# A change to a kernel

A Trainium2 kernel in raw Bass. Each change is traced through the code before it is run; then its result is given, and at the end why.

## The inputs

The reference program's inputs, by name, type and shape:

~~~text
x: float32 [12500, 64]
src: int32 [212500]
dst: int32 [212500]
edge_attr_32: float32 [212500, 32]
L0_gnn_W: float32 [64, 64]
L0_gnn_att_src: float32 [4, 16]
L0_gnn_att_dst: float32 [4, 16]
L0_gnn_bias: float32 [64]
L0_gnn_gamma: float32 [64]
L0_gnn_beta: float32 [64]
L1_gnn_Ws: float32 [3, 64, 64]
L1_gnn_bs: float32 [3, 64]
L1_gnn_W_out: float32 [64, 64]
L1_gnn_b_out: float32 [64]
L2_gnn_W1: float32 [5, 64, 128]
L2_gnn_b1: float32 [5, 128]
L2_gnn_W2: float32 [5, 128, 64]
L2_gnn_b2: float32 [5, 64]
L2_gnn_We1: float32 [5, 32, 64]
L2_gnn_be1: float32 [5, 64]
L2_gnn_We2: float32 [5, 64, 64]
L2_gnn_be2: float32 [5, 64]
L2_gnn_res_w: float32 [5]
L2_gnn_dot_scale: float32 [5]
L2_gnn_ln_g: float32 [5, 64]
L2_gnn_ln_b: float32 [5, 64]
L3_gnn_W: float32 [64, 64]
L3_gnn_gamma: float32 [64]
L3_gnn_beta: float32 [64]
~~~

## The kernel

This version passes the check below. Parts that the changes do not touch are left out, as marked.

~~~python
import concourse.bass as bass
from concourse import mybir
from collections import namedtuple
from contextlib import ExitStack
F32 = mybir.dt.float32
BF16 = mybir.dt.bfloat16
I32 = mybir.dt.int32
F8 = mybir.dt.float8e4
ALU = mybir.AluOpType
ACT = mybir.ActivationFunctionType
AX = mybir.AxisListType
P = 128
G = 8
# ... lines 14 to 68 left out
        self.semaphore, self.count = semaphore, 0
# ... lines 70 to 72 left out
def build(nc, L, src_idx, dst_tiles, dst_groups, x_in, attr, l0_params, l1_params, l2_params,
# ... lines 74 to 82 left out
    with ctx:
# ... lines 84 to 259 left out
        s_turn = sem("s_turn")
        s_idx = [sem(f"s_idx{u}") for u in range(U)]
        s_rows = [sem(f"s_rows{u}") for u in range(U)]
# ... lines 263 to 403 left out
        before = small[:, at:at + P]
# ... lines 405 to 582 left out
        def index_loads(sp, indices, after_rows=None, beside=None):
            for u in range(U):
                sp.dma_start(idx_buf[:, u, :], of_group(indices, u)).then_inc(s_idx[u], 16)
            def body(g, i, u, ahead):
                if beside:
                    beside(g, i, u)
                sp.wait_ge(s_rows[u], (i + 1) * (16 * G))
# ... lines 590 to 594 left out
        def gather(pool, source, slot_rows, wait_free):
            with pool.Fori(0, ITER) as i:
                for u in range(U):
                    pool.wait_ge(s_idx[u], (i + 1) * 16)
                    wait_free(pool, i * U + u, i, u)
                    pool.sem_inc(s_turn, 1)
                    for t in range(G):
# ... lines 602 to 604 left out
                        ).then_inc(s_rows[u], 16)
# ... lines 606 to 615 left out
        def make_onehot(dve, g, to, iota_bank, op=ALU.is_equal):
# ... lines 617 to 686 left out
        def strip_pass(block):
            @block.sync
            def _(sp):
# ... lines 690 to 697 left out
                def strip(s, i, h):
                    for k in range(CHUNKS):
                        sp.wait_ge(s_chunk_used, s * CHUNKS + (k + 1))
                        sp.sem_inc(s_turn, 1)
                        sp.dma_start(hot_words[:, k, :], strip_slice(s + 1, k)).then_inc(s_chunk[k], 16)
                with sp.Fori(0, (NS - 3) // 2) as i:
                    for h in range(2):
                        for n in range(2):
                            u = 2 * h + n
                            sp.wait_ge(s_rows[u], (i + 1) * (16 * G))
                            sp.sem_inc(s_turn, 1)
# ... lines 709 to 713 left out
            def _(pool):
                with pool.Fori(0, FARG // U) as i:
                    for u in range(U):
                        pool.wait_ge(s_idx[u], (i + 1) * 16)
                        pool.wait_ge(s_sum, i * U + (u + 1))
                        pool.sem_inc(s_turn, 1)
                        for t in range(G):
# ... lines 721 to 723 left out
                            ).then_inc(s_rows[u], 16)
# ... lines 725 to 734 left out
            def _(pe):
                N = CHUNKS * OPS
                pe.sem_inc(s_sum, U)
                def expand(s, n):
                    k, q = divmod(n, OPS)
                    if q == 0:
                        pe.wait_ge(s_chunk[k], (s + 1) * 16)
                        pe.sem_inc(s_turn, 1)
# ... lines 743 to 747 left out
                def aggregate(s, n, h):
# ... lines 749 to 752 left out
                    pe.sem_inc(s_turn, 1)
# ... lines 754 to 762 left out
                def far_group(g, i, u):
                    pe.wait_ge(s_rows[u], (i + 1) * (16 * G))
# ... lines 765 to 863 left out
        for counts, by in ((op_of, OPS_A_TURN), (filled_of, FILLED_A_TURN), (own_of, ADDS_A_TURN), (adds_of, ADDS_A_TURN)):
# ... lines 865 to 868 left out
        def work(i, pos, tail=False):
            if pos >= (TAIL if tail else TURN + TURN):
                return None
            if not tail:
                i, pos = i + pos // TURN, pos % TURN
            h, k, f = (REST if tail else CYCLE)[pos]
            m = pos + (TURN * (HS // 2) if tail else 0)
            turns = 0 if tail else i
            def count(counts, by):
                return turns * by + counts[m] if m in counts else None
            common = dict(n=i * TURN + pos, begins=isinstance(i, int) and i * TURN + pos == 0, side=pos % 2, op=count(op_of, OPS_A_TURN),
                          ring=op_of[m] % 2, own=count(own_of, ADDS_A_TURN), adds=count(adds_of, ADDS_A_TURN), added=added_of.get(m, 0),
                          follows_near=is_near(m - 1))
            if f is None:
                c = h * CHUNKS + k
                return Work(near=True, s=i * 2 + h, k=k, g=None, u=None, round=None, tiles=CELLS, slot=c % 2, attr=c % 2,
                            loads=i * CHUNKS + (c // 2 + 1), filled=count(filled_of, FILLED_A_TURN), **common)
            per = 2 * (CHUNKS - 1)
            return Work(near=False, s=None, k=None, g=i * per + f, u=f % U, round=i * (per // U) + (f // U + 1), tiles=G, slot=f % 2,
                        attr=2 + f % 2, loads=i * (per // 2) + (f // 2 + 1), filled=None, **common)
        def pair_of_banks(n):
            return banks[:, n % 2 * 2:n % 2 * 2 + 2, :].rearrange("p b e -> p (b e)")
        def hybrid_pass(block):
            w1, b1 = COLS["l2"](params, "We1"), COLS["l2"](params, "be1")
            w2 = COLS["l2"](params, "We2")
            @block.sync
            def _(sp):
                first = sp.value_load(slice_i[0:1, 0:1], min_val=0, max_val=NG - HF)
                sp.sem_inc(s_slice, 1)
                def indices(g, u):
                    sp.dma_start(idx_buf[:, u, :], of_group(src_idx, first + g)).then_inc(s_idx[u], 16)
                def far_attributes(g, slot):
                    sp.dma_start(attr_buf[:, 2 + slot, :, :].rearrange("p a e -> p (a e)"), of_group(attr, first + g)).then_inc(s_attr[2 + slot], 16)
                def cell_attributes(s, k, slot):
                    sp.dma_start(attr_buf[:, slot, :, :].rearrange("p a e -> p (a e)"),
                                 cell_attr[bass.ds(s, 1), :, k * 2 * P:(k + 1) * 2 * P].rearrange("o p e -> (o p) e")).then_inc(s_attr[slot], 16)
                def hot_chunk(s, k):
                    sp.dma_start(hot_words[:, k, :], strip_slice(s, k)).then_inc(s_chunk[k], 16)
                cell_attributes(0, 0, 0)
                far_attributes(0, 0)
                hot_chunk(0, 0)
                cell_attributes(0, 1, 1)
                far_attributes(1, 1)
                for u in range(U):
                    indices(u, u)
                for k in range(1, CHUNKS):
                    hot_chunk(0, k)
                def next_attributes(w):
                    sp.wait_ge(s_hid, w.n + 1)
                    sp.sem_inc(s_turn, 1)
                    if w.near:
                        k = w.k + 2
                        cell_attributes(w.s + k // CHUNKS, k % CHUNKS, w.slot)
                    else:
                        far_attributes(w.g + 2, w.slot)
                def turn(w, w_ahead, last):
                    if w_ahead and not (last and (w_ahead.k + 2 >= CHUNKS if w_ahead.near else w_ahead.g + 2 >= HF)):
                        next_attributes(w_ahead)
                    if last:
                        return
                    if w.near:
                        sp.wait_ge(s_added, w.n + (1 + AHEAD))
                        sp.sem_inc(s_turn, 1)
                        hot_chunk(w.s + 1, w.k)
                    else:
                        sp.wait_ge(s_rows[w.u], w.round * (16 * G))
                        sp.sem_inc(s_turn, 1)
                        indices(w.g + U, w.u)
                for pos in range(3):
                    next_attributes(work(0, pos))
                with sp.Fori(0, HS // 2) as i:
                    for pos in range(TURN):
                        turn(work(i, pos), work(i, pos + 3), False)
                for pos in range(TAIL):
                    turn(work(HS // 2, pos, True), work(HS // 2, pos + 3, True), True)
            @block.gpsimd
            def _(pool):
                with pool.Fori(0, HF // U) as i:
                    for u in range(U):
                        pool.wait_ge(s_idx[u], (i + 1) * 16)
                        pool.wait_ge(s_msg, i * U + (u + 1))
                        pool.sem_inc(s_turn, 1)
                        for t in range(G):
                            pool.indirect_dma_start(
                                out=edge_rows[:, u, t, :], out_offset=None, in_=table,
                                in_offset=bass.IndirectOffsetOnAxis(ap=idx_buf[:, u, t:t + 1], axis=0),
                            ).then_inc(s_rows[u], 16)
            @block.scalar
            def _(act):
                act.sem_inc(s_edge, 2)
                def copy_hidden(w):
                    act.wait_ge(s_hid, w.n + 1)
                    act.wait_ge(s_edge, w.n + 1)
                    act.activation(hidden[:, w.side, :], bank[4], ACT.Identity, bias=b1).then_inc(s_act_hid, 1)
                def high_part(w):
                    act.wait_ge(s_mult, w.n + 1)
                    act.wait_ge(s_added, w.n + (AHEAD - 1))
                    act.activation(sent[:, w.side, 0:w.tiles, 0:D], products[:, w.side, 0:w.tiles, :], ACT.Copy).then_inc(s_high, 1)
                def middle_part(w):
                    act.wait_ge(s_left, w.n + 1)
                    act.activation(sent[:, w.side, 0:w.tiles, D:2 * D], products[:, w.side, 0:w.tiles, :], ACT.Copy).then_inc(s_middle, 1)
                def turn(w_next, w_ahead):
                    if w_next:
                        high_part(w_next)
                    if w_ahead:
                        copy_hidden(w_ahead)
                    if w_next:
                        middle_part(w_next)
                copy_hidden(work(0, 0))
                copy_hidden(work(0, 1))
                turn(work(0, 0), work(0, 2))
                with act.Fori(0, HS // 2) as i:
                    for pos in range(TURN):
                        turn(work(i, pos + 1), work(i, pos + 3))
                for pos in range(TAIL):
                    turn(work(HS // 2, pos + 1, True), work(HS // 2, pos + 3, True))
            @block.tensor
            def _(pe):
                def hidden_layer(w):
                    pe.wait_ge(s_attr[w.attr], w.loads * 16)
                    if not w.begins:
                        pe.wait_ge(s_act_hid, w.n)
                    for pair in range(2):
                        ins = pe.matmul(bank[4][:, pair * 2 * P:(pair + 1) * 2 * P], w1[:, pair * P:(pair + 1) * P],
                                        attr_buf[:, w.attr, :, :].rearrange("p a e -> p (a e)"), start=True, stop=True)
                    ins.then_inc(s_hid, 1)
                def edge_features(w):
                    pe.wait_ge(s_leaky, w.n + 1)
                    if not w.begins:
                        pe.wait_ge(s_mult, w.n)
                    pe.matmul(bank[5], ones_bf, bias_parts.unsqueeze(1).broadcast_to([P, G, D]), start=True, stop=False)
                    for half in range(2):
                        for pair in range(2):
                            t, at = 4 * half + 2 * pair, (2 * pair + half) * P
                            ins = pe.matmul(bank[5][:, t * D:(t + 2) * D], hidden[:, w.side, at:at + P], w2,
                                            start=False, stop=(half == 1 and pair == 1))
                    ins.then_inc(s_edge, 1)
                def expand(w):
                    pe.wait_ge(s_chunk[w.k], w.s * 16 + 16)
                    pe.sem_inc(s_turn, 1)
                    for part, cells in enumerate((range(0, 4), range(4, CELLS))):
                        pe.wait_ge(s_free, w.op + (part + 1))
                        pe.sem_inc(s_turn, 1)
                        to = pair_of_banks(w.ring + part)
                        for j in cells:
                            for side in range(2):
                                ins = pe.matmul(to[:, j % 4 * 2 * P:j % 4 * 2 * P + 3 * D], hot_buf[:, w.k, j, side * P:(side + 1) * P],
                                                table_parts[:, 2 * (w.k * CELLS + j) + side, :], start=(side == 0), stop=(side == 1))
                        ins.then_inc(s_fill, 1)
                def add_up(w):
                    pe.wait_ge(s_message, w.n + 3)
                    if w.near:
                        if w.k == 0:
                            pe.wait_ge(s_strip, w.s + 1)
                        pe.sem_inc(s_turn, 1)
                        for j in range(CELLS):
                            for half in range(2):
                                ins = pe.matmul(bank[6][:, half * 3 * D:(half + 1) * 3 * D],
                                                hot_buf[:, w.k, j, (2 + half) * P:(3 + half) * P], sent[:, w.side, j, :],
                                                start=(w.k == 0 and j == 0 and half == 0), stop=(w.k == CHUNKS - 1 and j == CELLS - 1),
                                                skip_group_check=True)
                    else:
                        pe.wait_ge(s_hot, w.g + 1)
                        pe.wait_ge(s_free, w.op + 1)
                        for t in range(G):
                            ins = pe.matmul(pair_of_banks(w.ring)[:, 0:3 * D], group_hot[:, w.slot, t, :], sent[:, w.side, t, :],
                                            start=(t == 0), stop=(t == G - 1))
                    ins.then_inc(s_added, 1)
                def turn(w, w_later, w_ahead):
                    if w_ahead:
# ... lines 1039 to 1055 left out
            def _(dve):
# ... lines 1057 to 1080 left out
                def multiply(w):
# ... lines 1082 to 1087 left out
                    else:
                        dve.wait_ge(s_rows[w.u], w.round * (16 * G))
# ... lines 1090 to 1183 left out
        def max_pass(block):
# ... lines 1185 to 1203 left out
            def _(dve):
# ... lines 1205 to 1208 left out
                def split(g, i, u, n):
# ... lines 1210 to 1212 left out
                    if n == 0:
                        dve.wait_ge(s_rows[u], (i + 1) * (16 * G))
# ... lines 1215 to 1299 left out
        def attention_pass(block):
# ... lines 1301 to 1325 left out
            def _(pool):
                def record(n, slot):
                    pool.wait_ge(s_tr_sb, n + 2)
                    pool.wait_ge(s_split, n * 2 + 2)
                    pool.sem_inc(s_turn, 1)
                    for t in range(G):
                        pool.indirect_dma_start(
                            out=records, out_offset=bass.IndirectOffsetOnAxis(ap=idx_buf[:, slot, t:t + 1], axis=0),
                            in_=record_buf[slot][:, t, :], in_offset=None).then_inc(s_rows[slot], 16)
# ... lines 1335 to 1339 left out
                for slot in range(3):
                    pool.wait_ge(s_rows[slot], (THIRDS + (slot > 0)) * 16 * G)
            @block.scalar
            def _(act):
# ... lines 1344 to 1363 left out
                def record(n, slot, used):
                    act.wait_ge(s_tr, n + 4)
                    if used is not None:
                        act.wait_ge(s_rows[slot], used * (16 * G))
# ... lines 1368 to 1371 left out
            def _(dve):
# ... lines 1373 to 1436 left out
                def record(n, slot, used):
                    if used is not None:
                        dve.wait_ge(s_rows[slot], used * (16 * G))
# ... lines 1440 to 1488 left out
        def bring_chunks(block, x, summed=False, clear=False):
            @block.gpsimd
            def _(pool):
                def body(i):
                    if summed:
                        pool.wait_ge(s_ln_sum, i * 2 + 2)
                    for slot in range(2):
                        c = i * 2 + slot
                        pool.wait_ge(s_chunk_t, c + 1)
                        pool.sem_inc(s_turn, 1)
# ... lines 1499 to 1552 left out
        def layer_norm(dve, then, n, x, to, gamma=None, beta=None, signal=None, before=0):
# ... lines 1554 to 1572 left out
        def layer_norm_root(act, n, before=0):
# ... lines 1574 to 1627 left out
        def store_spans(sp, to, source, takes=1):
# ... lines 1629 to 1719 left out
        with nc.Block() as block:
# ... lines 1721 to 1723 left out
            def _(sp):
# ... lines 1725 to 1729 left out
                def strip(s, i, u, more):
                    for k in range(CHUNKS):
                        sp.wait_ge(s_hot_t_sb, s * (2 * CHUNKS) + (2 * k + 4))
                        sp.sem_inc(s_turn, 1)
                        sp.wait_ge(s_dst, s * CHUNKS + (k + 1))
                        sp.sem_inc(s_turn, 1)
# ... lines 1736 to 1738 left out
                        sp.sem_inc(s_turn, 1)
                        sp.dma_start(cell_attr[bass.ds(s, 1), :, k * 2 * P:(k + 1) * 2 * P].rearrange("o p e -> (o p) e"),
                                     attr_buf[:, (u + k) % 2, :, :].rearrange("p a e -> p (a e)")).then_inc(s_spill[(u + k) % 2], 16)
                    if more:
                        sp.wait_ge(s_chunk_x, s * CHUNKS + CHUNKS)
                        sp.sem_inc(s_turn, 1)
# ... lines 1745 to 1757 left out
            def _(pool):
                pool.iota(numbers_256, pattern=[[1, 2 * P]], base=0, channel_multiplier=0,
                          allow_small_or_imprecise_dtypes=True).then_inc(s_pool, 1)
                def strip(s, i, u, last):
                    pool.wait_ge(s_attr[u], (i + 1) * 16)
                    for k in range(CHUNKS):
                        pool.wait_ge(s_tr, s * CHUNKS + (k + 1))
                        pool.sem_inc(s_turn, 1)
# ... lines 1766 to 1769 left out
            def _(dve):
# ... lines 1771 to 1774 left out
                def strip(s, i, u, last):
                    dve.wait_ge(s_attr[u], (i + 1) * 16)
                    for k in range(CHUNKS):
# ... lines 1778 to 1782 left out
                        dve.sem_inc(s_turn, 1)
# ... lines 1784 to 1819 left out
            def _(act):
# ... lines 1821 to 1826 left out
                def strip(s, i, u, last):
                    for k in range(CHUNKS):
                        for part, tiles in enumerate((slice(0, 4), slice(4, 7))):
# ... lines 1830 to 1832 left out
                            act.sem_inc(s_turn, 1)
# ... lines 1834 to 2015 left out
        def between_layers(block, layer):
# ... lines 2017 to 2079 left out
            def _(pool):
                def gamma(j):
                    pool.wait_ge(s_ln_var, j * 4 + 4)
                    pool.sem_inc(s_turn, 1)
                    pool.tensor_tensor(span_of(tmp, j), span_of(tmp, j), over_blocks(ln_g[:, :], D, S), ALU.mult).then_inc(s_scaled, 1)
                def beta(j):
# ... lines 2086 to 2088 left out
                    pool.sem_inc(s_turn, 1)
# ... lines 2090 to 2222 left out
        with nc.Block() as block:
# ... lines 2224 to 2234 left out
            def _(dve):
# ... lines 2236 to 2252 left out
                layer_norm(dve, then, 1, whole(acc), x_outer[:, :, :], signal=s_turn, before=1)
            @block.sync
            def _(sp):
                stores = 0
                for k, q in enumerate(PIECES):
                    sp.wait_ge(s_turn, k + 1)
# ... lines 2259 to 2332 left out
~~~

## The check

Each version is built for the chip and then run in the instruction-level simulator with its race detector on. The run must end, and the outputs must be finite and agree with the reference within bounds. A version can fail by a data race, a semaphore race, a deadlock, NaN or inf, wrong values, a read of memory that it has not written, or a refusal by the build. The simulator fills memory that was never written with NaN and refuses most reads of bytes that still belong to an earlier tile.

## Change 1, to the kernel above

~~~diff
--- before.py
+++ after.py
@@ -949,6 +949,9 @@
                         pool.wait_ge(s_msg, i * U + (u + 1))
                         pool.sem_inc(s_turn, 1)
                         for t in range(G):
+                            if t >= 2:
+                                pool.wait_ge(s_rows[u], i * (16 * G) + (t - 1) * 16)
+                                pool.sem_inc(s_turn, 1)
                             pool.indirect_dma_start(
                                 out=edge_rows[:, u, t, :], out_offset=None, in_=table,
                                 in_offset=bass.IndirectOffsetOnAxis(ap=idx_buf[:, u, t:t + 1], axis=0),
~~~

### Trace

1. The diff has one hunk, in the `hybrid_pass` gpsimd block. Inside `for t in range(G)`, for t >= 2, it adds `pool.wait_ge(s_rows[u], i * (16 * G) + (t - 1) * 16)` and `pool.sem_inc(s_turn, 1)` ahead of the indirect gather. It touches semaphores `s_rows[u]` (a new waiter, new thresholds) and `s_turn` (more increments). No buffer, shape or index changes.

2. Arithmetic of the wait. G = 8, so each trip adds 8 × 16 = 128 to `s_rows[u]`. For i = 0: t = 2 waits for 16, t = 3 for 32, t = 7 for 96. For i = 1: t = 2 waits for 144, t = 7 for 224. At t, the gathers of this trip already issued are 0..t-1, worth up to t × 16. The threshold (t-1) × 16 is one gather less, so the intent is "all but the newest gather have landed".

3. Can the wait hang? At t = 2 of trip i the semaphore will eventually reach 128i + 32, and the wait asks for 128i + 16. At t = 7 it reaches 128i + 112 against 128i + 96. All needed gathers precede the wait on the same queue and themselves wait on nothing else. This requires that `s_rows[u]` starts at 0 in this pass; the existing waits `w.round * (16 * G)` with round = i + ... + 1 start at 128 and rest on the same base. No deadlock follows.

4. Is the value met by a unique set of increments? At t = 2, i = 0, two gathers on `s_rows[u]` are in flight: t = 0 and t = 1, each to add 16. The wait for 16 sits between. The Trainium skill's DMA page states that a DMA's increment arrives as +1 from each of 16 engines finishing independently, and that two DMAs in flight sharing a semaphore let a wait for the first pass through the second's early completions. So 16 can be met by, for example, 10 increments of gather 0 and 6 of gather 1. Different increments can meet the wait.

5. Is there anything that orders gather 0 before gather 1? Both are issued from `pool` back to back; at t = 1 the new condition `if t >= 2` is false, so no wait stands between them. Same queue is issue order, and the same page says that two DMAs through the same engine are not ordered in completion. Nothing closes this.

6. Did the passing code have such partial waits? The existing consumers wait for `w.round * (16 * G)`: dve in `multiply` and sp in `turn`, the full 128 per round. All eight gathers of the round are needed and the next round's gathers for that u are behind `s_idx[u]` at (i + 1) * 16, whose load `indices(w.g + U, w.u)` is issued only after sp's `s_rows` wait. So at those full waits only one set of increments can be present, and the old form is exact. The new waits break this property: they stop in the middle of a group whose members are concurrent.

7. Does the middle trip differ? For i = 1, u = 0, t = 2: the floor 128 was reached before `s_idx[0]` rose to 32, so the wait 144 again is between gathers 0 and 1 of the trip. At t = 3, threshold 160 with gathers 0, 1, 2 issued: any 32 of 48. The last trip repeats this at each u. The pattern occurs at the first group and at every one.

8. Is any data read on the strength of the loose wait? The gathers write distinct `edge_rows[:, u, t, :]` and read distinct columns of `idx_buf`, loaded already under `s_idx[u]`. So loosely passing the wait harms no bytes; values would be right. The race detector, however, judges the semaphore: a wait that different increments can meet is its own failure class.

9. The extra `pool.sem_inc(s_turn, 1)`: `s_turn` is incremented after waits by several engines in this pass, with no wait on it printed there. A later block has `sp.wait_ge(s_turn, k + 1)` together with `signal=s_turn`; a clear between them is in left-out lines. The printed pattern of increments from sp, pool and pe, with loop-dependent totals, suggests a reset before that use, though the deciding lines are left out. Operand legality: `wait_ge` with a loop expression matches existing `(i + 1) * 16` forms, so nothing new for the build.

10. Weighing: no memory hazard, no hang, values unaffected. The partial wait at t = 2 of the first group, met by a mixture of two unordered gathers' increments, is present on every schedule in which both are in flight, and nothing orders them. The forecast is a semaphore race, reported at the first such wait in the hybrid pass.

Verdict before the run: it fails with a semaphore race (chance of passing: 7 in 100).

### Result

The version failed with a semaphore race.

~~~text
SemaphoreRace: Pool (I-13321) waits for semaphore $129 s_rows0 >= 16, which can be met by Pool (I-13312) (incremented it to 16) and also by Pool (I-13315) (incremented it to 32): on hardware the wait may pass after either.
~~~

## Trying a fix

Step 4 names this fault: `s_rows0 >= 16` is the wait at t = 2, i = 0, and I-13312 and I-13315 are gathers 0 and 1. A repair must count every gather issued; waiting for all before each new pair keeps the bound of two in flight.

~~~diff
--- before.py
+++ after.py
@@ -950,6 +950,6 @@
                         pool.sem_inc(s_turn, 1)
                         for t in range(G):
-                            if t >= 2:
-                                pool.wait_ge(s_rows[u], i * (16 * G) + (t - 1) * 16)
+                            if t >= 2 and t % 2 == 0:
+                                pool.wait_ge(s_rows[u], i * (16 * G) + t * 16)
                                 pool.sem_inc(s_turn, 1)
                             pool.indirect_dma_start(
~~~

The waits now stand at t = 2, 4 and 6 for 32, 64 and 96 above the trip's base of 128 * i. Each equals everything issued on `s_rows[u]` so far, and later gathers are issued after the wait, so only one set of increments meets it. The full waits for 128 stay as they were. The remaining risk is the larger `s_turn` total, whose reset lies in left-out lines; it likely copes, since three additions a group are fewer than the change made. Chance of passing: 90 in 100.

The patched version passed the check.

The run confirms that waits for 32, 64 and 96 have one set of increments each; the patched version was not run on a chip. It cures the ambiguity and keeps two gathers in flight per `s_rows[u]`; across slots, the last pair of one u can overlap the next u's first. It gives up the newest gather's overlap at even t. The forecast's `s_turn` remark guessed at left-out lines. That a repair must count every gather issued was too strict: a separate semaphore for each gather in flight would also give each wait a single set of increments (not run).

## Why change 1 failed

The rule comes from the message: a wait must not be one that different increments can meet. Inside a run of unordered gathers on one semaphore, only a threshold equal to everything issued so far has a single set of increments.

Before the change these lines were protected by the full waits: `multiply` and `turn` ask for `w.round * (16 * G)`, and the next round's gathers for that u stay behind `s_idx[u]`.

On a chip the loose wait could pass early, but the printed lines let no access rest on it: `multiply` and `indices` wait for the full round. So only the checker objects (not run).

The trace in hindsight. Steps 4 and 5 decided it, and they hold. Step 9's doubt on `s_turn` rested on left-out lines. The patched version adds three increments of `s_turn` per group, at t = 2, 4 and 6, and passes; the failing version's six per group, for t = 2 to 7, were not run in a passing version.

To carry over. When a wait is added inside a run of DMAs that share one semaphore, check that every increment it does not count is ordered after the wait, or after the increments it counts. Where the DMAs already issued are unordered among themselves, that means a threshold equal to everything issued on that semaphore so far; a lower one can be met by a later DMA's increments.
